# A change to a kernel

A Trainium2 kernel in Tile. Each change is traced through the code before it is run; then its result is given, and at the end why.

## The inputs

From the reference program:

~~~python
kernel_name = 'mk_perceiver_d1_seqx_r2_412ca3'
~~~

The reference program's inputs, by name, type and shape:

~~~text
x: float32 [16, 64, 512]
ctx_1024: float32 [16, 512, 512]
mask_BxS2_bf1: bool [16, 512]
L0_xattn_g_x: float32 [512]
L0_xattn_b_x: float32 [512]
L0_xattn_g_l: float32 [512]
L0_xattn_b_l: float32 [512]
L0_xattn_w_q: float32 [512, 512]
L0_xattn_w_kv: float32 [512, 1024]
L0_xattn_w_out: float32 [512, 512]
L0_xattn_g_o: float32 [512]
L0_xattn_b_o: float32 [512]
L0_attn_Wq: float32 [512, 512]
L0_attn_Wk: float32 [512, 512]
L0_attn_Wv: float32 [512, 512]
L0_attn_Wo: float32 [512, 512]
L0_attn_lambda_q1: float32 [32]
L0_attn_lambda_k1: float32 [32]
L0_attn_lambda_q2: float32 [32]
L0_attn_lambda_k2: float32 [32]
L0_attn_ln_w: float32 [64]
L0_attn_ln_b: float32 [64]
L0_ffn_w_gate: float32 [1408, 512]
L0_ffn_w_up: float32 [1408, 512]
L0_ffn_w_down: float32 [512, 1408]
~~~

## The kernel

This version passes the check below. Parts that the changes do not touch are left out, as marked.

~~~python
import math
from contextlib import ExitStack
import concourse.bass as bass
import concourse.tile as tile
from concourse import mybir
from concourse.masks import make_identity
from concourse._compat import with_exitstack
F32 = mybir.dt.float32
F32R = mybir.dt.float32r
U32 = mybir.dt.uint32
U8 = mybir.dt.uint8
AF = mybir.ActivationFunctionType
ALU = mybir.AluOpType
AX = mybir.AxisListType
PSUM = bass.MemoryType.PSUM
DRAM = bass.MemoryType.DRAM
P = 128
D = 512
KC = D // P
B = 16
S = 64
N = 512
NJ = N // P
NT = B * S // P
FF = 1408
BLK = 16
CHUNKS = [(at, min(D, FF - at)) for at in range(0, FF, D)]
MASKED = 3.0e38
BIG = 3.4e38
LN_EPS = 1e-5
RMS_EPS = 1e-8
HEAD_DIM = 32
LAMBDA_INIT = 0.8 - 0.6 * math.exp(-0.3 * 12)
MAGIC = 1.5 * 2.0**22
SHADE = 2.0**-21
def f32(t):
    return t.bitcast(F32)
class Common:
    def __init__(self, ctx, tc):
        nc = tc.nc
        self.tc, self.nc = tc, nc
        const = ctx.enter_context(tc.tile_pool(name="const", bufs=1))
        self.const = const
        self.ident = const.tile([P, P], F32, tag="ident", name="ident")
        make_identity(nc, self.ident)
        self.mhalf = const.tile([P, 8], F32, tag="mhalf", name="mhalf")
        nc.gpsimd.memset(self.mhalf, -0.5)
        self.mmagic = const.tile([P, 1], F32, tag="mmagic", name="mmagic")
        nc.gpsimd.memset(self.mmagic, -MAGIC)
        self.masked = const.tile([P, 1], F32, tag="masked", name="masked")
        nc.gpsimd.memset(self.masked, -MASKED)
        self.rsw, self.rsT = (const.tile([P, 32], F32, tag=n, name=n) for n in ("rsw", "rsT"))
        nc.gpsimd.memset(self.rsw, 0.0)
        self.x_mv = const.tile([P, NT, 3], F32, tag="x_mv", name="x_mv")
        self.x = [const.tile([P, D], F32, tag=f"x{t}", name=f"x{t}") for t in range(NT)]
        self.small = ctx.enter_context(tc.tile_pool(name="small", bufs=4))
        self.slots = ctx.enter_context(tc.tile_pool(name="slots", bufs=1))
        self.ps_mm = ctx.enter_context(tc.tile_pool(name="ps_mm", bufs=3, space=PSUM))
        self.ps_sim = ctx.enter_context(tc.tile_pool(name="ps_sim", bufs=2, space=PSUM))
        self.ps_av = ctx.enter_context(tc.tile_pool(name="ps_av", bufs=1, space=PSUM))
    def in_order(self):
        last = {}
        for ins in self.nc.cur_bb.bb.instructions:
            if ins.engine in last:
                self.tc.add_manual_dep(
                    ins,
                    last[ins.engine],
                    mybir.DependencyInfo(mybir.DependencyClass.NoSync, mybir.DependencyReason.DATA),
                    reason="in_order",
                )
            last[ins.engine] = ins.name
    def slot(self, n, name, dt=F32R, shape=(P, KC, D)):
        return self.slots.tile(list(shape), dt, tag=f"s{n}", name=name)
    def mm(self, name):
        return self.ps_mm.tile([P, D], F32, tag="mm", name=name)
    def tr(self, name):
        return self.ps_mm.tile([P, D], F32, tag="mm", name=name)
    def two(self, name):
        return self.ps_sim.tile([P, 2, D], F32, tag="sim", name=name)
    def product(self, *args, **kwargs):
        for _ in self.terms(*args, **kwargs):
            pass
    def terms(self, ps, parts, ks, start=True, stop=True):
        terms = [(0, 2), (0, 3), (1, 2)]
        n, last = 0, len(terms) * len(ks) - 1
        for i, j in terms:
            for k in ks:
                p = parts(k)
                self.nc.tensor.matmul(
                    ps, lhsT=p[i], rhs=p[j], start=start and n == 0, stop=stop and n == last
                )
                n += 1
            yield
    def split(self, hi, lo, src, by=None):
        self.nc.scalar.copy(hi, src)
        (by or self.nc.vector).tensor_tensor(lo, src, f32(hi), ALU.subtract)
    def rstd(self, var, n, eps, scale, name):
        nc = self.nc
        r = self.small.tile([P, n], F32, tag=f"rstd{n}", name=f"rstd_{name}")
        nc.gpsimd.tensor_scalar(r, var, scale, eps, ALU.mult, ALU.add)
        nc.gpsimd.tensor_tensor(r, r, self.mhalf[:, :n], ALU.pow)
        return r
    def moments(self, src, name, out=None):
        nc = self.nc
        st = self.small.tile([P, 6], F32, tag="st", name=f"st_{name}")
        mv = out if out is not None else self.small.tile([P, 2], F32, tag="mv", name=f"mv_{name}")
        nc.vector.bn_stats(st, src)
        nc.vector.bn_aggr(mv, st)
        r = mv[:, 1:2]
        nc.gpsimd.tensor_scalar(r, r, 1.0, LN_EPS, ALU.mult, ALU.add)
        nc.gpsimd.tensor_tensor(r, r, self.mhalf[:, :1], ALU.pow)
        return mv
    def normalize(self, dst, src, name, mv=None):
        mv = self.moments(src, name) if mv is None else mv
        self.nc.vector.tensor_scalar(dst, src, mv[:, 0:1], mv[:, 1:2], ALU.subtract, ALU.mult)
    def shift(self, src, name, mv):
        self.moments(src, name, mv[:, :2])
        self.nc.gpsimd.tensor_scalar(
            mv[:, 2:3], mv[:, 0:1], mv[:, 1:2], -1.0, ALU.mult, ALU.mult
        )
    def shifted(self, dst, src, mv):
        self.nc.scalar.activation(dst, src, AF.Identity, bias=mv[:, 2:3], scale=mv[:, 1:2])
    def transpose_chunks(self, pt, src, n):
        for c in range(n):
            self.nc.tensor.transpose(
                pt[:, c * P : (c + 1) * P], src[:, c * P : (c + 1) * P], self.ident
            )
    def fp4(self, *args, **kwargs):
        for _ in self.fp4_steps(*args, **kwargs):
            pass
    def fp4_steps(self, pool, w, n, name, first=None, second=None, tag="q_e"):
# ... lines 132 to 134 left out
        def blocks(t):
            return t.rearrange("p (n b) -> p n b", b=BLK)
        def spread(t):
            return t.unsqueeze(2).to_broadcast([P, nb, BLK])
        m = self.small.tile([P, nb], F32, tag="q_m", name=f"qm_{name}")
        s = self.small.tile([P, nb], F32, tag="q_s", name=f"qs_{name}")
        e = pool.tile([P, n], F32, tag=tag, name=f"qe_{name}")
        nc.vector.tensor_reduce(m, blocks(w), AX.X, ALU.max, apply_absolute_value=True)
        nc.vector.tensor_scalar(s, m, 1.0 / 6.0, 1e-12, ALU.mult, ALU.max)
        nc.vector.tensor_scalar(m, s, 1.0 + SHADE, None, ALU.mult)
        nc.vector.reciprocal(m, m)
        yield True
        first.tensor_tensor(blocks(w), blocks(w), spread(m), ALU.mult)
        yield True
        nc.vector.tensor_scalar(
            e.bitcast(U32), w.bitcast(U32), 0x7F800000, None, ALU.bitwise_and
        )
        nc.scalar.activation(e, e, AF.Relu, bias=self.mmagic, scale=MAGIC)
        yield True
        nc.vector.scalar_tensor_tensor(w, e, MAGIC, w, ALU.add, ALU.add)
        nc.vector.scalar_tensor_tensor(w, w, MAGIC, e, ALU.subtract, ALU.subtract)
        yield True
        second.tensor_tensor(blocks(w), blocks(w), spread(s), ALU.mult)
        yield True
GB = 4
GT = GB // 2
class Scratch:
    def __init__(self, ctx, tc):
        pool = ctx.enter_context(tc.tile_pool(name="scratch", bufs=1, space=DRAM))
        def dram(name, shape):
            return pool.tile(shape, F32, tag=name, name=name)
# ... lines 166 to 169 left out
        self.gu = {
            (w, c): dram(f"{w}_d{c}", [P, 2, KC, n])
            for w in ("g", "u")
            for c, (_, n) in enumerate(CHUNKS)
        }
        self.dn = [dram(f"d_d{c}", [P, 2, n // P, D]) for c, (_, n) in enumerate(CHUNKS)]
class Quantise:
    EVERY = 4
    def __init__(self, cm, sc, i):
        self.cm, self.sc = cm, sc
        self.jobs = []
        for c, (at, n) in enumerate(CHUNKS):
            for w, name in (("g", "w_gate"), ("u", "w_up")):
                self.jobs += [(w, c, k, i[name][k * P : (k + 1) * P, at : at + n]) for k in range(KC)]
        for c, (at, n) in enumerate(CHUNKS):
            self.jobs += [
                ("d", c, k, i["w_down"][at + k * P : at + (k + 1) * P, :]) for k in range(n // P)
            ]
        self.jobs.reverse()
        self.clock, self.active = 0, []
    def home(self, w1, w2):
        self.w1, self.w2 = w1, w2
    def tick(self, new=True):
        if new and self.jobs and self.clock % self.EVERY == 0:
            self.active.append(self.piece(*self.jobs.pop()))
        self.clock += 1
        self.active = [job for job in self.active if next(job, None)]
    def finish(self, all=False):
        while self.active or (all and self.jobs):
            self.tick(all)
    def piece(self, which, c, k, src):
        cm, nc = self.cm, self.cm.nc
        name, n = f"{which}_{c}_{k}", src.shape[1]
        w = self.w2.tile([P, D], F32, tag="tri", bufs=3, name=f"qw_{name}")[:, :n]
        nc.sync.dma_start(w, src)
        yield True
        yield True
        yield from cm.fp4_steps(self.w1, w, n, name, True, True)
        hl = self.w1.tile([P, 2, D], F32R, tag="q_hl", name=f"qhl_{name}")[:, :, :n]
        hi, lo = hl[:, 0, :], hl[:, 1, :]
        nc.vector.transpose(f32(lo), w)
        nc.scalar.copy(hi, f32(lo))
        yield True
        nc.vector.tensor_tensor(lo, f32(lo), f32(hi), ALU.subtract)
        yield True
        dst = self.sc.dn[c] if which == "d" else self.sc.gu[which, c]
        nc.sync.dma_start(dst[:, :, k, :], f32(hl))
class Context:
    def __init__(self, cm, sc, i):
        self.cm, self.sc, self.i = cm, sc, i
        self.nat, self.mv, self.rs, self.row, self.done = {}, {}, {}, {}, {}
        self.raw = None
    def load(self, b):
        if b < B:
            self.nat[b] = self.cm.slot(11, f"nat_{b}", F32)
            self.cm.nc.sync.dma_start(self.nat[b], self.i["ctx"][b].rearrange("(j p) d -> p j d", p=P))
            self.mv[b] = self.cm.small.tile([P, NJ, 2], F32, tag="cmv", name=f"cmv_{b}")
    def stats(self, b, j):
        if b < B:
            nc = self.cm.nc
            st = self.cm.small.tile([P, 6], F32, tag="st", name=f"cst_{b}_{j}")
            nc.vector.bn_stats(st, self.nat[b][:, j, :])
            nc.vector.bn_aggr(self.mv[b][:, j, :], st)
    def spread(self, b):
        if b >= B:
            return
        cm, nc, mv = self.cm, self.cm.nc, self.mv.pop(b)
        self.nat.pop(b)
        rs = self.rs[b] = cm.small.tile([P, NJ], F32, tag="rs", name=f"rs_{b}")
        nc.gpsimd.tensor_scalar(rs, mv[:, :, 1], 1.0, LN_EPS, ALU.mult, ALU.add)
        nc.gpsimd.tensor_tensor(rs, rs, cm.mhalf[:, :NJ], ALU.pow)
        nc.gpsimd.tensor_copy(cm.rsw[:, :NJ], rs)
    def flat(self, b):
        if b < B:
            cm, nc = self.cm, self.cm.nc
            nc.vector.transpose(cm.rsT, cm.rsw)
            rows = self.sc.rs[b].rearrange("o (j q n) -> q (o j) n", j=NJ, n=32)
            for q in range(P // 32):
                nc.sync.dma_start(rows[q], cm.rsT[q * 32 : q * 32 + NJ, :])
    def every(self, b):
        if b < B:
            self.row[b] = self.cm.slots.tile([P, N], F32, tag="row", bufs=2, name=f"row_{b}")
            self.cm.nc.sync.dma_start(self.row[b], self.sc.rs[b].to_broadcast([P, N]))
    def fetch(self, b, c):
        if b < B:
            if self.raw is None:
                self.raw = self.cm.slot(10, "raw", F32)
            self.cm.nc.sync.dma_start(self.raw[:, c, :], self.i["ctxT"][b][c * P : (c + 1) * P, :])
    def high(self, b, c):
        if b < B:
            if c == 0:
                self.done[b] = tuple(
                    self.cm.slot(6 + 2 * (b % 2) + h, f"x{h}_{b}") for h in range(2)
                )
            self.cm.nc.scalar.copy(self.done[b][0][:, c, :], self.raw[:, c, :])
    def low(self, b, c):
        if b < B:
            hi, lo = (t[:, c, :] for t in self.done[b])
            by = (self.cm.nc.vector, self.cm.nc.gpsimd)[c % 2]
            by.tensor_tensor(lo, self.raw[:, c, :], f32(hi), ALU.subtract)
class CrossWeights:
    NAMES = ("g_l", "b_l", "b_x", "g_x")
    def __init__(self, cm, i):
        self.cm, self.i = cm, i
        self.vec = cm.const.tile([P, len(self.NAMES) * KC], F32, tag="vec", name="vec")
        self.gl, self.bl, self.bx, self.gx = (
            self.vec[:, n * KC : (n + 1) * KC] for n in range(len(self.NAMES))
        )
        self.bq, self.bv = (cm.const.tile([P, KC], F32, tag=n, name=n) for n in ("bq", "bv"))
    def load(self, pool):
        self.rows = pool.tile([len(self.NAMES) * KC, P], F32, tag="vec", name="vec_rows")
        for n, name in enumerate(self.NAMES):
            self.cm.nc.sync.dma_start(
                self.rows[n * KC : (n + 1) * KC, :], self.i[name].rearrange("(c p) -> c p", p=P)
            )
    def turn(self):
        cm, nc = self.cm, self.cm.nc
        n = len(self.NAMES) * KC
        pt = cm.tr("vec_t")[:, :n]
        nc.tensor.transpose(pt, self.rows, cm.ident[:n, :n])
        nc.scalar.copy(self.vec, pt)
        nc.gpsimd.tensor_tensor(self.bl, self.bl, self.bx, ALU.subtract)
class SelfConstants:
    def __init__(self, cm, i):
        self.cm, self.i = cm, i
        nc, const = cm.nc, cm.const
        self.cos = const.tile([P, HEAD_DIM], F32, tag="cos", name="cos")
        self.sin = const.tile([P, HEAD_DIM], F32, tag="sin", name="sin")
        self.neglam = const.tile([P, 1], F32, tag="neglam", name="neglam")
        self.lnwb = const.tile([P, 2], F32, tag="lnwb", name="lnwb")
    def load(self):
        cm, nc, i = self.cm, self.cm.nc, self.i
        nc.sync.dma_start(self.cos, i["cos"])
        nc.sync.dma_start(self.sin, i["sin"])
        self.lv = cm.const.tile([P, 4, HEAD_DIM], F32, tag="lv", name="lv")
        for n, name in enumerate(("lq1", "lq2", "lk1", "lk2")):
            nc.sync.dma_start(self.lv[:, n, :], i[name].partition_broadcast(P))
    def work(self):
        cm, nc, lv = self.cm, self.cm.nc, self.lv
        nc.vector.tensor_tensor(lv[:, :2, :], lv[:, :2, :], lv[:, 2:, :], ALU.mult)
        dots = cm.const.tile([P, 2], F32, tag="dots", name="dots")
        nc.vector.tensor_reduce(dots, lv[:, :2, :], AX.X, ALU.add)
        nc.scalar.activation(dots, dots, AF.Exp)
        nc.vector.tensor_tensor(self.neglam, dots[:, 1:2], dots[:, 0:1], ALU.subtract)
        nc.vector.tensor_scalar(self.neglam, self.neglam, -LAMBDA_INIT, None, ALU.add)
    def load_norm(self, pool):
        self.rows = pool.tile([2, P], F32, tag="lnwb", name="lnwb_rows")
        for n, name in enumerate(("ln_w", "ln_b")):
            for h in range(2):
                self.cm.nc.sync.dma_start(
                    self.rows[n : n + 1, h * S : (h + 1) * S],
                    self.i[name].rearrange("(o p) -> o p", o=1),
                )
    def turn_norm(self):
        cm, nc = self.cm, self.cm.nc
        pt = cm.ps_av.tile([P, D], F32, tag="av", name="lnwb_t")[:, :2]
        nc.tensor.transpose(pt, self.rows, cm.ident[:2, :2])
        nc.vector.tensor_scalar(self.lnwb, pt, 1.0 - LAMBDA_INIT, None, ALU.mult)
def latents(tc, cm, sc, i, cw, cx, sa):
    with ExitStack() as ctx:
        _latents(ctx, tc, cm, sc, i, cw, cx, sa)
def _latents(ctx, tc, cm, sc, i, cw, cx, sa):
    nc = tc.nc
    pool = ctx.enter_context(tc.tile_pool(name="l_1", bufs=1, reuse_waits="tile"))
    groups = [range(g * GT, (g + 1) * GT) for g in range(NT // GT)]
    ones = pool.tile([P, P], F32, tag="ones", name="ones")
    nc.gpsimd.memset(ones, 1.0 / D)
    w_q = cm.slot(4, "wqh"), cm.slot(5, "wql")
    w_k = tuple(pool.tile([P, KC, D], F32R, tag=f"wk{h}", name=f"wk{h}") for h in "hl")
# ... lines 339 to 342 left out
    raws, lns, rows, zs, mvs, sums = {}, {}, {}, {}, {}, {}
    def load(*tiles):
        for p in tiles:
            nc.sync.dma_start(cm.x[p], i["x"][p * P : (p + 1) * P, :])
    def weight(name, *ks):
        for k in ks:
            raws[name, k] = pool.tile([P, D], F32, tag="raw", bufs=9, name=f"raw_{name}_{k}")
            nc.sync.dma_start(raws[name, k], source[name][k * P : (k + 1) * P, :])
    def high(name, w, k):
        nc.scalar.copy(w[0][:, k, :], raws[name, k])
    def low(name, w, k, by=None):
        by = by or (nc.vector, nc.gpsimd)[k % 2]
        by.tensor_tensor(w[1][:, k, :], raws[name, k], f32(w[0][:, k, :]), ALU.subtract)
    def split(name, w, *ks):
        for k in ks:
            high(name, w, k)
            low(name, w, k)
    def moments(p):
        st = cm.small.tile([P, 6], F32, tag="st", name=f"st_l_{p}")
        mv = mvs[p] = cm.small.tile([P, 2], F32, tag="mv", name=f"mv_l_{p}")
        nc.vector.bn_stats(st, cm.x[p])
        nc.vector.bn_aggr(mv, st)
        r = mv[:, 1:2]
        nc.gpsimd.tensor_scalar(r, r, 1.0 + LN_EPS, LN_EPS * LN_EPS, ALU.mult, ALU.add)
        nc.gpsimd.tensor_tensor(r, r, cm.mhalf[:, :1], ALU.pow)
    def norm(p):
        zs[p] = pool.tile([P, D], F32, tag="lz", bufs=2, name=f"lz_{p}")
        cm.normalize(zs[p], cm.x[p], f"l_{p}", mvs.pop(p))
    def turn(p):
        g, n = divmod(p, GT)
        if n == 0:
            lns[g] = tuple(
                pool.tile([P, KC, GT * P], F32R, tag=f"ln{h}", bufs=2, name=f"ln{h}_{g}") for h in "hl"
            )
        pt = cm.tr(f"lt_{p}")
        cm.transpose_chunks(pt, zs.pop(p), KC)
        ln = pool.tile([P, KC, P], F32, tag="ln", bufs=2, name=f"ln_{p}")
        for k in range(KC):
            src, scale, bias = pt[:, k * P : (k + 1) * P], cw.gl[:, k : k + 1], cw.bl[:, k : k + 1]
            if p == 1:
                nc.vector.tensor_scalar(ln[:, k, :], src, scale, bias, ALU.mult, ALU.add)
            else:
                nc.scalar.activation(ln[:, k, :], src, AF.Identity, bias=bias, scale=scale)
        rows[p] = ln
    def upper(*tiles):
        for p in tiles:
            g, n = divmod(p, GT)
            nc.vector.tensor_copy(lns[g][0][:, :, n * P : (n + 1) * P], rows[p])
    def lower(*tiles):
        for p in tiles:
            g, n = divmod(p, GT)
            hi, lo = (t[:, :, n * P : (n + 1) * P] for t in lns[g])
            nc.vector.tensor_tensor(lo, rows.pop(p), f32(hi), ALU.subtract)
    def bias(name, k):
        if k == 0:
            sums["b", name] = pool.tile([P, D], F32, tag="ws", name=f"ws_b{name}")
            nc.vector.tensor_scalar(sums["b", name], raws[name, 0], cw.bx[:, :1], None, ALU.mult)
        else:
            acc = sums["b", name]
            nc.vector.scalar_tensor_tensor(
                acc, raws[name, k], cw.bx[:, k : k + 1], acc, ALU.mult, ALU.add
            )
    def bias_sum(name, out, factor):
        ps = cm.ps_av.tile([P, D], F32, tag="av", name=f"b{name}")[:, :KC]
        acc = sums.pop(("b", name))
        for m in range(KC):
            nc.tensor.matmul(
                ps[:, m : m + 1],
                lhsT=acc[:, m * P : (m + 1) * P],
                rhs=ones[:, :1],
                start=True,
                stop=True,
            )
        nc.vector.tensor_scalar(out, ps, D * factor, None, ALU.mult)
    def scale(name, *ks):
        for k in ks:
            nc.scalar.mul(raws[name, k], raws[name, k], cw.gx[:, k : k + 1])
    def add(name, k):
        if k == 1:
            sums[name] = pool.tile([P, D], F32, tag="ws", name=f"ws_{name}")
            nc.gpsimd.tensor_tensor(sums[name], raws[name, 0], raws[name, 1], ALU.add)
        else:
            nc.gpsimd.tensor_tensor(sums[name], sums[name], raws[name, k], ALU.add)
    def mean(name):
        sums[name, "ps"] = cm.ps_av.tile([P, D], F32, tag="av", name=f"mean_{name}")
        nc.tensor.matmul(sums[name, "ps"], lhsT=ones, rhs=sums[name], start=True, stop=True)
    def centre(name, k):
        nc.vector.tensor_tensor(raws[name, k], raws[name, k], sums[name, "ps"], ALU.subtract)
    todo = {}
    def during(n, do, *args):
        todo.setdefault(n, []).append((do, args))
    done = 0
    def then():
        nonlocal done
        for do, args in todo.pop(done, ()):
            do(*args)
        done += 1
    def heads(g, what, w, dst, scale, bias=None):
        hi, lo = lns[g]
        st = pool.tile([P, KC, GT * P], F32, tag=f"{what}st", name=f"{what}st_{g}")
        def take(m, ps):
            if bias is None:
                nc.scalar.copy(st[:, m, :], ps)
            else:
                nc.scalar.activation(
                    st[:, m, :], ps, AF.Identity, bias=bias[:, m : m + 1], scale=scale
                )
# ... lines 450 to 452 left out
        for m in range(KC):
            cols = slice(m * P, (m + 1) * P)
            ps = cm.mm(f"l{what}_{g}_{m}")[:, : GT * P]
            terms = cm.terms(
                ps,
                lambda k, cols=cols: (w[0][:, k, cols], w[1][:, k, cols], hi[:, k, :], lo[:, k, :]),
                range(KC),
            )
# ... lines 461 to 472 left out
        for at, done, _ in ready:
            take(at, done)
        nc.sync.dma_start(dst[g], st)
    def values(g):
        hi, lo = lns[g]
        for n, p in enumerate(groups[g]):
            rows = slice(n * P, (n + 1) * P)
            ps = cm.mm(f"lv_{p}")
            cm.product(
                ps,
                lambda k: (hi[:, k, rows], lo[:, k, rows], w_v[0][:, k, :], w_v[1][:, k, :]),
                range(KC),
            )
            vst = pool.tile([P, D], F32, tag="vst", bufs=2, name=f"vst_{p}")
            then()
            nc.scalar.copy(vst, ps)
            nc.sync.dma_start(sc.v[p], vst)
    load(0, 1)
# ... lines 491 to 556 left out
    during(39, cx.spread, 1)
    for g, _ in enumerate(groups):
        heads(g, "k", w_k, sc.k, 1.0)
        heads(g, "q", w_q, sc.q, S**-0.5, cw.bq)
# ... lines 561 to 567 left out
def cross_attention(tc, cm, sc, i, cw, cx, w1, w2, att, quant):
# ... lines 569 to 573 left out
    for e in range(2):
        t = w2.tile([P, S + N + S + KC * S], F32, tag=f"fx{e}", name=f"mask{e}")
# ... lines 576 to 579 left out
    for name in ("g_o", "b_o"):
        rows_o[name] = w2.tile([P, D], F32, tag=name, name=name)
        nc.gpsimd.dma_start(rows_o[name], i[name].partition_broadcast(P))
    def columns_of(r):
        first = S * (1 - r)
        return slice(first, first + N + S), slice(S - first, S - first + N)
    state = {}
    half = (N + S) // 2
    def begin(b):
        if b >= B:
            return
        p, e = divmod(b, 2)
        g, n = divmod(b, GB)
        mine = slice(n * S, (n + 1) * S)
        mu = w1.tile([P, N], U8, tag="mu", name=f"mu_{b}")
        nc.sync.dma_start(mu, i["mask"][b : b + 1, :].to_broadcast([P, N]))
        with nc.allow_non_contiguous_dma(reason="the latents of a batch"):
            nc.sync.dma_start(queries[e], sc.q[g][:, :, mine])
        vl = w2.tile([P, D], F32, tag="two_l", bufs=2, name=f"vl_{b}")
# ... lines 599 to 605 left out
        state[b] = dict(mu=mu, vl=vl, k=[], v=[], tot=cm.small.tile([P, KC], F32, tag="tot", name=f"tot_{b}"))
    def mask(b):
        if b < B:
            nc.scalar.activation(
                masks[b % 2][:, S : S + N], state[b]["mu"], AF.Identity, bias=cm.masked, scale=MASKED
            )
    homes = [(w2, "four0"), (w1, "four1"), (w1, "four2"), (w1, "k0"), (w1, "k1"), (w1, "k2")]
    ends = {}
    def around(b, *ms):
        for m in ms if b < B else ():
            pool, tag = homes[(b * KC + m) % len(homes)]
            g, n = divmod(b, GB)
            mine = slice(n * S, (n + 1) * S)
            k = ends[b, m] = pool.tile([P, S + N + S], F32, tag=tag, name=f"k_{b}_{m}")
            with nc.allow_non_contiguous_dma(reason="the latents of a batch"):
                nc.sync.dma_start(k[:S, S + N :], sc.k[g][:S, m, mine])
                nc.sync.dma_start(k[S:, :S], sc.k[g][S:, m, mine])
    def keys(b, m):
        k = ends.pop((b, m))
        hi, lo = cx.done[b]
        cols = slice(m * P, (m + 1) * P)
        ps = cm.mm(f"pk_{b}_{m}")
        cm.product(
            ps, lambda c: (w_k[0][:, c, cols], w_k[1][:, c, cols], hi[:, c, :], lo[:, c, :]), range(KC)
        )
        nc.vector.tensor_tensor(k[:, S : S + N], ps, cx.row[b], ALU.mult)
        state[b]["k"].append(k)
    def values(b, t):
        hi, lo = cx.done[b]
        cols = slice(t * P, (t + 1) * P)
        ps = cm.mm(f"pv_{b}_{t}")
        cm.product(
            ps,
            lambda k: (hi[:, k, cols], lo[:, k, cols], w_v[0][:, k, :], w_v[1][:, k, :]),
            range(KC),
        )
        v = w1.tile([P, D], F32, tag="v", bufs=4, name=f"v_{b}_{t}")
        nc.scalar.mul(v, ps, cx.rs[b][:, t : t + 1])
        state[b]["v"].append(v)
    def scores(b, a):
        st = state[b]
        st["sim", a] = pss = [cm.two(f"sim_{b}_{a}_{r}") for r in range(2)]
        for h in range(2):
            for r in range(2):
                rows = slice(r * S, (r + 1) * S)
                at = columns_of(r)[0].start + h * half
                for c in range(2):
                    m = 2 * a + c
                    nc.tensor.matmul(
                        pss[r][c * S : (c + 1) * S, h, :half],
                        lhsT=queries[b % 2][rows, m, :],
                        rhs=st["k"][m][rows, at : at + half],
                        start=True,
                        stop=True,
                    )
    def softmax(b, a):
        st = state[b]
        st["pr", a] = w1.tile([P, 2, N + S], F32, tag="pr", bufs=2, name=f"pr_{b}_{a}")
        def two(t):
            return t.rearrange("p (h n) -> p h n", h=2)
        for r, ps in enumerate(st.pop(("sim", a))):
            mask = masks[b % 2][:, columns_of(r)[0]]
            pr = st["pr", a][:, r, :]
            least = cm.small.tile([P, 1], F32, tag="least", name=f"least_{b}_{a}_{r}")
# ... lines 670 to 676 left out
    def turn(b, a, r):
        st = state[b]
        pt = cm.tr(f"prt_{b}_{a}_{r}")
        cm.transpose_chunks(pt, st["pr", a][:, r, columns_of(r)[1]], NJ)
        turned(b, a, r, pt)
    def turned(b, a, r, pt):
        prT = w1.tile([P, NJ, P], F32, tag="prT", bufs=4, name=f"prT_{b}_{a}_{r}")
        nc.scalar.copy(prT, pt.rearrange("p (j q) -> p j q", q=P))
        state[b]["prT", a, r] = prT
    def turn_both(b):
        pt = cm.two(f"prt_{b}")
        for r in range(2):
            cm.transpose_chunks(pt[:, r, :], state[b]["pr", 1][:, r, columns_of(r)[1]], NJ)
        for r in range(2):
            turned(b, 1, r, pt[:, r, :])
    def turn_latents(b):
        st = state[b]
        prl = w2.tile([P, 2, P], F32, tag="two_h", bufs=2, name=f"prl_{b}")
        pt = cm.tr(f"prlt_{b}")[:, : 2 * P].rearrange("p (n q) -> p n q", q=P)
        for a in range(2):
            pr = st.pop(("pr", a)).rearrange("p r t -> p (r t)")
            nc.tensor.transpose(pt[:, a, :], pr[:, N : N + P], cm.ident)
        nc.scalar.copy(prl, pt)
        st["prl"] = prl
    def weigh(b, a, r):
        st = state[b]
        prT = st.pop(("prT", a, r))
        if (a, r) == (0, 0):
            st["av"] = cm.ps_av.tile([P, KC, S], F32, tag="av", name=f"av_{b}")
        lat = (st["prl"][:, a, :], st["vl"])
        pairs = [(prT[:, j, :], st["v"][j]) for j in range(NJ - 1)]
        pairs += [lat, (prT[:, NJ - 1, :], st["v"][NJ - 1])]
        for n, (w, v) in enumerate(pairs):
            for c in range(2):
                rows = slice(c * S, (c + 1) * S)
                at = (4 * a + 2 * c + r) * S
                nc.tensor.matmul(
                    st["av"][rows, 2 * a + r, :],
                    lhsT=w[:, rows],
                    rhs=v[:, at : at + S],
                    start=(n == 0),
                    stop=(n == len(pairs) - 1),
                )
    def collect(b):
        p, e = divmod(b, 2)
        st = state.pop(b)
        rt = cm.small.tile([P, KC], F32, tag="rt", name=f"rt_{b}")
        nc.vector.reciprocal(rt, st["tot"])
        if e == 0:
            state["o", p] = w1.tile([P, 2, 2, 2, S], F32, tag="o", bufs=2, name=f"o_{p}")
        o = state["o", p]
        for c in range(2):
            rows = slice(c * S, (c + 1) * S)
            nc.vector.tensor_tensor(
                o[e * S : (e + 1) * S, :, c, :, :],
                st["av"][rows].rearrange("p (a r) d -> p a r d", r=2),
                rt[rows].rearrange("p (a r) -> p a r", r=2).unsqueeze(3).to_broadcast([S, 2, 2, S]),
                ALU.mult,
            )
    def out_turn(p):
        o = state.pop(("o", p))
        pt = cm.tr(f"ot_{p}")
        cm.transpose_chunks(pt, o.rearrange("p a c r d -> p (a c r d)"), KC)
        oh = w1.tile([P, KC, P], F32R, tag="oh", name=f"oh_{p}")
        ol = w2.tile([P, KC, P], F32R, tag="ol", name=f"ol_{p}")
# ... lines 742 to 750 left out
    def out_product(p):
        oh, ol = state.pop(("oT", p))
        po = cm.mm(f"po_{p}")
        cm.product(
            po, lambda k: (oh[:, k, :], ol[:, k, :], w_o[0][:, k, :], w_o[1][:, k, :]), range(KC)
        )
        state["po", p] = po, cm.moments(po, f"o_{p}")
    def out_norm(p):
        po, mv = state.pop(("po", p))
        z = w2.tile([P, D], F32, tag="one", name=f"oz_{p}")
        cm.normalize(z, po, f"o_{p}", mv)
        state["oz", p] = z
    def out_add(p):
        z = state.pop(("oz", p))
        nc.gpsimd.tensor_tensor(z, z, rows_o["g_o"], ALU.mult)
        nc.gpsimd.tensor_tensor(z, z, rows_o["b_o"], ALU.add)
        nc.gpsimd.tensor_tensor(cm.x[p], cm.x[p], z, ALU.add)
    def out_moments(p):
        cm.shift(cm.x[p], f"a_{p}", cm.x_mv[:, p, :])
    raw_o = {}
    def load_o(k):
        raw_o[k] = w1.tile([P, D], F32, tag="o", bufs=2, name=f"raw_wo_{k}")
        nc.sync.dma_start(raw_o[k], i["w_out"][k * P : (k + 1) * P, :])
    def weight_o(k):
        raw = raw_o.pop(k)
        cm.split(w_o[0][:, k, :], w_o[1][:, k, :], raw, nc.gpsimd)
    def finish(b):
        for a in range(2):
            for r in range(2):
                weigh(b, a, r)
        collect(b)
# ... lines 782 to 786 left out
    for b in range(B):
        def tick():
            if b:
                quant.tick()
# ... lines 791 to 838 left out
        if last:
            att.split("Wq", 3)
            att.load("Wv")
        if b == 0:
            load_o(0)
# ... lines 844 to 882 left out
        cx.spread(b + 2)
        mask(b + 1)
        quant.tick()
        cx.load(b + 3)
    turn_both(B - 1)
    turn_latents(B - 1)
    att.product(0, "Wq")
    att.split("Wv", 0, 1)
    att.split("Wv", 2, 3)
    finish(B - 1)
    att.rope(0, "Wq")
    att.norm(1)
    att.product(0, "Wk")
    att.rope(0, "Wk")
    out_turn(NT - 1)
    att.product(0, "Wv")
    att.values(0)
    out_moments(NT - 2)
    att.end(0, sum=False)
    att.split("Wo", 0, 1)
    att.sum(0)
    att.product(1, "Wq")
    att.mix(0)
    att.product(1, "Wk")
    att.rope(1, "Wq")
    att.product(1, "Wv")
    att.values(1)
    att.rope(1, "Wk")
    att.norm(2)
    out_product(NT - 1)
    att.split("Wo", 2, 3)
    out_norm(NT - 1)
    att.end(1)
    assert not quant.active and not quant.jobs
    return {2: lambda: out_add(NT - 1), 3: lambda: out_moments(NT - 1)}
class SelfAttention:
    RAW = {"Wq": 10, "Wk": 11, "Wv": 10, "Wo": 11}
    HOME = {"Wq": 6, "Wk": 0, "Wv": 8, "Wo": 2}
    def __init__(self, cm, i, sa, w1, w2):
        self.cm, self.nc, self.i, self.sa, self.w1, self.w2 = cm, cm.nc, i, sa, w1, w2
        self.W, self.st = {}, {}
    def load(self, name):
        raw = self.st[name, "raw"] = self.cm.slot(self.RAW[name], f"{name}r", F32)
        self.nc.sync.dma_start(raw, self.i[name].rearrange("(k p) n -> p k n", p=P))
    def split(self, name, *ks):
        cm, raw = self.cm, self.st[name, "raw"]
        if ks[0] == 0:
            at = self.HOME[name]
            self.W[name] = cm.slot(at, f"{name}h"), cm.slot(at + 1, f"{name}l")
        hi, lo = self.W[name]
        for k in ks:
            cm.split(hi[:, k, :], lo[:, k, :], raw[:, k, :], (self.nc.vector, self.nc.gpsimd)[k % 2])
    def norm(self, t):
        cm = self.cm
        z = self.w2.tile([P, D], F32, tag="tri", bufs=3, name=f"z_{t}")
        cm.shifted(z, cm.x[t], cm.x_mv[:, t, :])
        self.st["z", t] = z
    def turn(self, t):
        cm, w2 = self.cm, self.w2
        pt = cm.tr(f"zt_{t}")
        cm.transpose_chunks(pt, self.st.pop(("z", t)), KC)
        zh = w2.tile([P, KC, P], F32R, tag="two_h", bufs=2, name=f"zh_{t}")
        zl = w2.tile([P, KC, P], F32R, tag="two_l", bufs=2, name=f"zl_{t}")
        cm.split(zh, zl, pt.rearrange("p (k n) -> p k n", n=P))
        self.st["zT", t] = zh, zl
    def product(self, t, name):
        zh, zl = self.st["zT", t]
        ps = self.cm.two(f"{name}_{t}")[:, 0, :] if name == "Wk" else self.cm.mm(f"{name}_{t}")
        wh, wl = self.W[name]
        self.cm.product(
            ps, lambda k: (zh[:, k, :], zl[:, k, :], wh[:, k, :], wl[:, k, :]), range(KC)
        )
        self.st["ps", t, name] = ps
    def values(self, t):
        v = self.st["v", t] = self.w1.tile([P, D], F32, tag="v", bufs=4, name=f"v_{t}")
        self.nc.scalar.copy(v, self.st.pop(("ps", t, "Wv")))
    def rope(self, t, name):
        nc, w1, sa = self.nc, self.w1, self.sa
        ps = self.st.pop(("ps", t, name))
        name = f"{name[1]}_{t}"
        G = D // HEAD_DIM
        cos = sa.cos.unsqueeze(1).to_broadcast([P, G, HEAD_DIM])
        sin = sa.sin.rearrange("p (n two) -> p n two", two=2)
        pairs = ps.rearrange("p (g n two) -> p g n two", g=G, two=2)
        c = w1.tile([P, D], F32, tag="prT", bufs=4, name=f"rc_{name}")
        s = w1.tile([P, D], F32, tag="o", bufs=2, name=f"rs_{name}")
        turned = s.rearrange("p (g n two) -> p g n two", g=G, two=2)
        def by_head(t):
            return t.rearrange("p (g n) -> p g n", g=G)
        nc.vector.tensor_tensor(by_head(c), by_head(ps), cos, ALU.mult)
        for n in range(2):
            nc.vector.tensor_tensor(
                turned[:, :, :, n],
                pairs[:, :, :, 1 - n],
                sin[:, :, n].unsqueeze(1).to_broadcast([P, G, HEAD_DIM // 2]),
                ALU.mult,
            )
        nc.gpsimd.tensor_tensor(c, c, s, ALU.add)
        self.st[name[0], t] = c
    def turn_qk(self, t):
        cm = self.cm
        for what, tag in (("q", "q_e"), ("k", "k0")):
            pt = cm.tr(f"{what}t_{t}")
            cm.transpose_chunks(pt, self.st.pop((what, t)), KC)
            turned = self.w1.tile([P, KC, P], F32, tag=tag, name=f"{what}T_{t}")
            self.nc.scalar.copy(turned, pt.rearrange("p (k n) -> p k n", n=P))
            self.st[what + "T", t] = turned
    def scores(self, t):
        qT, kT = self.st.pop(("qT", t)), self.st.pop(("kT", t))
        ps = self.st["sc", t] = [self.cm.two(f"sc_{t}_{n}") for n in range(2)]
        for c in range(KC):
            for e in range(2):
                cols = slice(e * S, (e + 1) * S)
                for s in range(4):
                    rows = slice(s * 32, (s + 1) * 32)
                    self.nc.tensor.matmul(
                        ps[s // 2][cols, s % 2, c * S : (c + 1) * S],
                        lhsT=qT[rows, c, cols],
                        rhs=kT[rows, c, cols],
                        start=True,
                        stop=True,
                    )
    def softmax(self, t):
        nc = self.nc
        mx = self.cm.small.tile([P, 16], F32, tag="mx", name=f"mx_{t}")
        ex = self.st["ex", t] = self.w1.tile([P, 16, S], F32, tag="q_hl", name=f"ex_{t}")
        for n, ps in enumerate(self.st.pop(("sc", t))):
            half = slice(8 * n, 8 * n + 8)
            sc = ps[:, :, : KC * S].rearrange("p s (c t) -> p s c t", t=S)
            m = mx[:, half].rearrange("p (s c) -> p s c", s=2)
            nc.vector.tensor_reduce(m, sc, AX.X, ALU.max)
            nc.vector.tensor_tensor(
                ex[:, half, :].rearrange("p (s c) t -> p s c t", s=2),
                sc,
                m.unsqueeze(3).to_broadcast([P, 2, KC, S]),
                ALU.subtract,
            )
    def exp(self, t):
        ex = self.st["ex", t]
        self.nc.scalar.activation(ex, ex, AF.Exp, scale=HEAD_DIM**-0.25)
    def sum(self, t):
        nc = self.nc
        sm = self.st["sm", t] = self.cm.small.tile([P, 16], F32, tag="sm", name=f"sm_{t}")
        nc.vector.tensor_reduce(sm, self.st["ex", t], AX.X, ALU.add)
        nc.vector.reciprocal(sm, sm)
        second = sm.rearrange("p (h two c) -> p h two c", h=2, two=2)[:, :, 1, :]
        nc.vector.tensor_scalar_mul(second, second, self.sa.neglam)
    def mix(self, t):
        nc = self.nc
        ex, sm = self.st.pop(("ex", t)), self.st.pop(("sm", t))
        nc.vector.tensor_tensor(ex, ex, sm.unsqueeze(2).to_broadcast([P, 16, S]), ALU.mult)
        w = self.st["w", t] = self.w1.tile([P, 8, S], F32, tag="k1", name=f"w_{t}")
        both = ex.rearrange("p (h two c) t -> p h two c t", h=2, two=2)
        nc.gpsimd.tensor_tensor(
            w.rearrange("p (c h) t -> p h c t", h=2), both[:, :, 0], both[:, :, 1], ALU.add
        )
    def turn_w(self, t):
        cm, nc = self.cm, self.nc
        w = self.st.pop(("w", t))
        pt = cm.tr(f"wt_{t}").rearrange("p (h n) -> p h n", n=S)
        for h in range(8):
            for e in range(2):
                rows = slice(e * S, (e + 1) * S)
                nc.tensor.matmul(
                    pt[rows, h, :],
                    lhsT=w[rows, h, :],
                    rhs=cm.ident[rows, rows],
                    start=True,
                    stop=True,
                )
        wT = self.st["wT", t] = self.w2.tile([P, 8, S], F32, tag="four0", name=f"wT_{t}")
        nc.scalar.copy(wT, pt)
    def weigh(self, t):
        v, wT = self.st.pop(("v", t)), self.st.pop(("wT", t))
        po = self.st["po", t] = self.cm.ps_av.tile([P, 8, S], F32, tag="av", name=f"o_{t}")
        for h in range(8):
            for e in range(2):
                rows = slice(e * S, (e + 1) * S)
                self.nc.tensor.matmul(
                    po[rows, h, :],
                    lhsT=wT[rows, h, :],
                    rhs=v[rows, h * S : (h + 1) * S],
                    start=True,
                    stop=True,
                )
    def squares(self, t):
        o = self.st["o", t] = self.w1.tile([P, 8, S], F32, tag="oh", name=f"on_{t}")
        self.nc.scalar.activation(o, self.st["po", t], AF.Square)
    def rms(self, t):
        cm = self.cm
        ms = cm.small.tile([P, 8], F32, tag="ms", name=f"ms_{t}")
        self.nc.vector.tensor_reduce(ms, self.st["o", t], AX.X, ALU.add)
        self.st["r", t] = cm.rstd(ms, 8, RMS_EPS, 1.0 / S, f"o_{t}")
    def scale(self, t):
        r = self.st.pop(("r", t)).unsqueeze(2).to_broadcast([P, 8, S])
        self.nc.vector.tensor_tensor(self.st["o", t], self.st.pop(("po", t)), r, ALU.mult)
    def turn_o(self, t):
        cm, nc, sa = self.cm, self.nc, self.sa
        o = self.st.pop(("o", t))
        pt = cm.tr(f"ot_{t}")
        cm.transpose_chunks(pt, o.rearrange("p h d -> p (h d)"), KC)
        oT = self.w2.tile([P, KC, P], F32, tag="ol", name=f"oT_{t}")
        nc.scalar.activation(
            oT,
            pt.rearrange("p (k n) -> p k n", n=P),
            AF.Identity,
            bias=sa.lnwb[:, 1:2],
            scale=sa.lnwb[:, 0:1],
        )
        oh = self.w1.tile([P, KC, P], F32R, tag="pr", bufs=2, name=f"oh_{t}")
        ol = self.w1.tile([P, KC, P], F32R, tag="pr", bufs=2, name=f"ol_{t}")
        cm.split(oh, ol, oT, nc.gpsimd)
        self.st["oT", t] = oh, ol
    def out(self, t):
        cm = self.cm
        oh, ol = self.st.pop(("oT", t))
        ps = cm.mm(f"wo_{t}")
        wh, wl = self.W["Wo"]
        cm.product(
            ps, lambda k: (oh[:, k, :], ol[:, k, :], wh[:, k, :], wl[:, k, :]), range(KC)
        )
        self.nc.vector.tensor_tensor(cm.x[t], ps, cm.x[t], ALU.add)
    def end(self, n, sum=True):
        if n < NT:
            self.turn_qk(n)
        if 0 <= n - 1:
            self.turn_w(n - 1)
        if n + 1 < NT:
            self.turn(n + 1)
        if n < NT:
            self.scores(n)
        if 0 <= n - 1:
            self.weigh(n - 1)
            self.squares(n - 1)
        if n < NT:
            self.softmax(n)
            self.exp(n)
        if 0 <= n - 1:
            self.rms(n - 1)
        if n < NT and sum:
            self.sum(n)
    def rest(self, ff, last):
# ... lines 1125 to 1127 left out
        def steps(n, part):
            for _ in range(parts[n][part] if n in parts else 0):
                next(norms)()
        for n in range(2, NT):
# ... lines 1132 to 1138 left out
            self.rope(n, "Wq")
            self.product(n, "Wv")
            if n == NT - 1:
                ff.weights(("u", 1), ("d", 0))
# ... lines 1143 to 1184 left out
class FeedForward:
    def __init__(self, tc, cm, sc, w1, w2, out):
        self.tc, self.cm, self.nc, self.sc, self.out = tc, cm, tc.nc, sc, out
        self.w1, self.w2 = w1, w2
        self.W, self.st = {}, {}
        self.steps = [(t, c) for t in range(2) for c in range(2)] + [(t, 2) for t in range(2)]
        self.steps += [(t, c) for t in range(2, NT) for c in range(len(CHUNKS))]
    def weights(self, *names):
        at = {
            ("g", 0): (4, 5),
            ("u", 0): (10, 11),
            ("d", 0): (6, 7),
            ("g", 1): (0, 1),
            ("u", 1): (8, 9),
# ... lines 1199 to 1203 left out
        bufs = {"prT": 4, "v": 4, "o": 2, "pr": 2}
        for w, c in names:
            src = self.sc.dn[c] if w == "d" else self.sc.gu[w, c]
            _, _, nk, n = src.shape
            for h, home in enumerate(at[w, c]):
# ... lines 1209 to 1211 left out
                else:
                    pieces = []
                    for x, tag in enumerate(home):
                        many = 2 if tag in ("four1", "four2", "q_hl", "pr") else 1
                        t = self.w1.tile(
# ... lines 1217 to 1223 left out
    def norm(self, t):
        for step in self.norm_steps(t):
            step()
    def norm_steps(self, t):
        cm, w2, st = self.cm, self.w2, self.st
        def begin():
            st["mv", t] = mv = cm.small.tile([P, 3], F32, tag="mv3", name=f"mv_f_{t}")
            cm.shift(cm.x[t], f"f_{t}", mv)
        def norm():
            z = st["z", t] = w2.tile([P, D], F32, tag=("g_o", "b_o")[t % 2], name=f"fz_{t}")
            cm.shifted(z, cm.x[t], st.pop(("mv", t)))
            st["fp4", t] = cm.fp4_steps(w2, z, D, f"x_{t}", True, True, tag="one")
        return [begin, norm] + 5 * [lambda: next(st["fp4", t])]
    def turn(self, t):
        cm, w2 = self.cm, self.w2
        pt = cm.tr(f"xt_{t}")
        cm.transpose_chunks(pt, self.st.pop(("z", t)), KC)
        both = w2.tile([P, 2, KC, P], F32R, tag=f"fx{t % 2}", name=f"fx_{t}")
        cm.split(both[:, 0], both[:, 1], pt.rearrange("p (k n) -> p k n", n=P))
        self.st["x", t] = both[:, 0], both[:, 1]
    def half(self, s, w, ps):
        t, c = s
        xh, xl = self.st["x", t]
        wh, wl = self.W[w, c, 0], self.W[w, c, 1]
        self.cm.product(ps, lambda k: (xh[:, k, :], xl[:, k, :], wh[k], wl[k]), range(KC))
    def gate(self, s):
        t, c = s
        both = self.cm.two(f"gu_{t}_{c}")
        self.st["gu", s] = [both[:, w, : CHUNKS[c][1]] for w in range(2)]
        self.half(s, "g", self.st["gu", s][0])
    def up(self, s):
        self.half(s, "u", self.st["gu", s][1])
    def hidden(self, s):
        self.gated(s)
        self.quantise(s)
    def gated(self, s):
        nc, w2 = self.nc, self.w2
        t, c = s
        width = CHUNKS[c][1]
        pg, pu = self.st.pop(("gu", s))
        h = w2.tile([P, D], F32, tag="tri", bufs=3, name=f"h_{t}_{c}")[:, :width]
        nc.scalar.activation(h, pg, AF.Silu)
        nc.vector.tensor_tensor(h, pu, h, ALU.mult)
        self.st["h", s] = h
    def quantise(self, s):
        t, c = s
        self.cm.fp4(self.w2, self.st["h", s], CHUNKS[c][1], f"h_{t}_{c}", tag="one")
    def turn_h(self, s):
        cm, w2 = self.cm, self.w2
        t, c = s
        n = CHUNKS[c][1]
        nk = n // P
        pt = cm.tr(f"ht_{t}_{c}")
        cm.transpose_chunks(pt, self.st.pop(("h", s)), nk)
        hh = w2.tile([P, KC, P], F32R, tag="two_h", bufs=2, name=f"hh_{t}_{c}")[:, :nk, :]
        hl = w2.tile([P, KC, P], F32R, tag="two_l", bufs=2, name=f"hl_{t}_{c}")[:, :nk, :]
        cm.split(hh, hl, pt[:, :n].rearrange("p (k n) -> p k n", n=P))
        self.st["hT", s] = hh, hl
    def down(self, s):
        cm, nc = self.cm, self.nc
# ... lines 1284 to 1286 left out
        if c == 0:
            if t % 2:
                self.st["dn", t] = cm.mm(f"dn_{t}")
            else:
                self.st["dn", t] = cm.ps_av.tile([P, D], F32, tag="av", name=f"dn_{t}")
        ps = self.st["dn", t]
# ... lines 1293 to 1301 left out
        if last:
            y = self.w2.tile([P, D], F32, tag="ol", name=f"y_{t}")
# ... lines 1304 to 1322 left out
    def rest(self):
        for n in range(3, len(self.steps) + 3):
            self.step(n)
@with_exitstack
def kernel_body(ctx: ExitStack, tc: tile.TileContext, i: dict, out: bass.AP):
    cm = Common(ctx, tc)
# ... lines 1329 to 1334 left out
    w2 = ctx.enter_context(tc.tile_pool(name="work_2", bufs=1, reuse_waits="tile"))
    w1 = ctx.enter_context(tc.tile_pool(name="work_1", bufs=1, reuse_waits="tile"))
# ... lines 1337 to 1341 left out
_INS = {
# ... lines 1343 to 1355 left out
    "Wk": "L0_attn_Wk",
    "Wv": "L0_attn_Wv",
    "Wo": "L0_attn_Wo",
    "lq1": "L0_attn_lambda_q1",
# ... lines 1360 to 1368 left out
def _rope_tables():
    import numpy as np
    d = HEAD_DIM
    inv = (1.0 / np.float32(10000.0) ** (np.arange(0, d, 2, dtype=np.float32) / np.float32(d))).astype(np.float32)
    freqs = np.arange(S, dtype=np.float32)[:, None] * inv[None, :]
    freqs = np.repeat(freqs, 2, axis=-1).astype(np.float32)
    cos, sin = np.cos(freqs), np.sin(freqs)
    sin[:, 0::2] *= -1.0
    return [np.ascontiguousarray(np.tile(a, (P // S, 1)).astype(np.float32)) for a in (cos, sin)]
def _squares(w):
    n, k = w.shape
    return w.reshape(n // 32, 32, k // 32, 32).transpose(2, 1, 0, 3).reshape(k, n)
def kernel(**inputs):
    import numpy as _np
# ... lines 1383 to 1388 left out
    given["ctxT"] = _np.ascontiguousarray(given["ctx"].transpose(0, 2, 1))
    for name in ("Wq", "Wk", "Wv", "Wo"):
        given[name] = _np.ascontiguousarray(given[name].T)
    for name in ("w_gate", "w_up", "w_down"):
# ... lines 1393 to 1398 left out
    for name, a in given.items():
        arrays[f"in_{name}_dram"] = a
        args[name] = nc.dram_tensor(
            f"in_{name}_dram", a.shape, _mybir.dt.from_np(a.dtype), kind="ExternalInput"
        ).ap()
    out = nc.dram_tensor("out_0_dram", (B * S, D), F32, kind="ExternalOutput").ap()
    with _tile.TileContext(nc, schedule_with_timeline_sim=True) as tc:
        kernel_body(tc, args, out)
    r = _run(nc, [arrays], core_ids=[0])
    return r.results[0]["out_0_dram"].reshape(B, S, D)
~~~

## The check

Each version is built for the chip and then run in the instruction-level simulator with its race detector on. The run must end, and the outputs must be finite and agree with the reference within bounds. A version can fail by a data race, a semaphore race, a deadlock, NaN or inf, wrong values, a read of memory that it has not written, or a refusal by the build. The simulator fills memory that was never written with NaN and refuses most reads of bytes that still belong to an earlier tile. Tile gives a tile its slot at its first write; tiles of one tag take their slots in the order in which the code first writes them, while other ready work may be reordered; a deadlock over slots is found when the kernel is built. The race detector takes semaphore waits and drains, with what follows from them, as order. Queue order serves between TensorE's matmuls and transposes, except in the row-tile case below; on another engine it does not order a compute instruction's write after an earlier compute instruction's read, whatever the distance. It also counts as data races, when nothing orders them, two engines on one PSUM bank and 32-partition quadrant, reads included; two matmuls from different row tiles of one tiling mode into one bank and quadrant; and two Pool instructions in which different Q7 cores both read or both write the same 16 partitions, the cores being counted from each operand's start partition. A wait on an engine's compute instruction covers its earlier compute instructions. Most reads of SBUF or PSUM bytes last written under another tensor's name are refused, padding included.

## Change 1, to the kernel above

~~~diff
--- before.py
+++ after.py
@@ -915,6 +915,8 @@
     att.end(1)
     assert not quant.active and not quant.jobs
     return {2: lambda: out_add(NT - 1), 3: lambda: out_moments(NT - 1)}
+def by_half(t):
+    return t.rearrange("p (c h) d -> p h c d", h=2)
 class SelfAttention:
     RAW = {"Wq": 10, "Wk": 11, "Wv": 10, "Wo": 11}
     HOME = {"Wq": 6, "Wk": 0, "Wv": 8, "Wo": 2}
@@ -954,8 +956,11 @@
         )
         self.st["ps", t, name] = ps
     def values(self, t):
-        v = self.st["v", t] = self.w1.tile([P, D], F32, tag="v", bufs=4, name=f"v_{t}")
-        self.nc.scalar.copy(v, self.st.pop(("ps", t, "Wv")))
+        v = self.st["v", t] = self.w1.tile([P, 2, KC, S], F32, tag="v", bufs=4, name=f"v_{t}")
+        ps = self.st.pop(("ps", t, "Wv")).rearrange("p (c h d) -> p c h d", h=2, d=S)
+        for e in range(2):
+            for h in range(2):
+                self.nc.scalar.copy(v[h * S : (h + 1) * S, e], ps[e * S : (e + 1) * S, :, h, :])
     def rope(self, t, name):
         nc, w1, sa = self.nc, self.w1, self.sa
         ps = self.st.pop(("ps", t, name))
@@ -1039,35 +1044,33 @@
     def turn_w(self, t):
         cm, nc = self.cm, self.nc
         w = self.st.pop(("w", t))
-        pt = cm.tr(f"wt_{t}").rearrange("p (h n) -> p h n", n=S)
-        for h in range(8):
-            for e in range(2):
-                rows = slice(e * S, (e + 1) * S)
-                nc.tensor.matmul(
-                    pt[rows, h, :],
-                    lhsT=w[rows, h, :],
-                    rhs=cm.ident[rows, rows],
-                    start=True,
-                    stop=True,
-                )
-        wT = self.st["wT", t] = self.w2.tile([P, 8, S], F32, tag="four0", name=f"wT_{t}")
-        nc.scalar.copy(wT, pt)
+        pt = cm.tr(f"wt_{t}")
+        cm.transpose_chunks(pt, w.rearrange("p h t -> p (h t)"), KC)
+        wT = self.st["wT", t] = self.w2.tile([P, KC, P], F32, tag="four0", name=f"wT_{t}")
+        nc.scalar.copy(wT, pt.rearrange("p (c n) -> p c n", n=P))
     def weigh(self, t):
         v, wT = self.st.pop(("v", t)), self.st.pop(("wT", t))
-        po = self.st["po", t] = self.cm.ps_av.tile([P, 8, S], F32, tag="av", name=f"o_{t}")
-        for h in range(8):
-            for e in range(2):
-                rows = slice(e * S, (e + 1) * S)
-                self.nc.tensor.matmul(
-                    po[rows, h, :],
-                    lhsT=wT[rows, h, :],
-                    rhs=v[rows, h * S : (h + 1) * S],
-                    start=True,
-                    stop=True,
-                )
+        even = self.cm.ps_av.tile([P, D], F32, tag="av", name=f"o_{t}_0")
+        po = self.st["po", t] = [
+            ps[:, : KC * S].rearrange("p (c d) -> p c d", d=S)
+            for ps in (even, self.cm.tr(f"o_{t}_1"))
+        ]
+        for c in range(KC):
+            for h in range(2):
+                rows = slice(h * S, (h + 1) * S)
+                for e in range(2):
+                    cols = slice(e * S, (e + 1) * S)
+                    self.nc.tensor.matmul(
+                        po[h][cols, c, :],
+                        lhsT=wT[rows, c, cols],
+                        rhs=v[rows, e, c, :],
+                        start=True,
+                        stop=True,
+                    )
     def squares(self, t):
         o = self.st["o", t] = self.w1.tile([P, 8, S], F32, tag="oh", name=f"on_{t}")
-        self.nc.scalar.activation(o, self.st["po", t], AF.Square)
+        for h, po in enumerate(self.st["po", t]):
+            self.nc.scalar.activation(by_half(o)[:, h], po, AF.Square)
     def rms(self, t):
         cm = self.cm
         ms = cm.small.tile([P, 8], F32, tag="ms", name=f"ms_{t}")
@@ -1075,7 +1078,10 @@
         self.st["r", t] = cm.rstd(ms, 8, RMS_EPS, 1.0 / S, f"o_{t}")
     def scale(self, t):
         r = self.st.pop(("r", t)).unsqueeze(2).to_broadcast([P, 8, S])
-        self.nc.vector.tensor_tensor(self.st["o", t], self.st.pop(("po", t)), r, ALU.mult)
+        for h, po in enumerate(self.st.pop(("po", t))):
+            self.nc.vector.tensor_tensor(
+                by_half(self.st["o", t])[:, h], po, by_half(r)[:, h], ALU.mult
+            )
     def turn_o(self, t):
         cm, nc, sa = self.cm, self.nc, self.sa
         o = self.st.pop(("o", t))
~~~

### Trace

1. The hunks, in order.
- `by_half`: a view `"p (c h) d -> p h c d"`, head = 2c + h.
- `values`: `v` becomes `[P, 2, KC, S]` (tag "v", bufs=4, 2048 B as before), written by four ScalarE copies from the `Wv` PSUM tile, two of them across partition halves.
- `turn_w`: 16 identity matmuls become four 128×128 transposes into one "mm" tile; `wT` is `[P, KC, P]`, tag "four0", 2048 B.
- `weigh`: output in two PSUM tiles, `o_{t}_0` (tag "av", bufs=1) and the new `o_{t}_1` (tag "mm", bufs=3), 256 columns each.
- `squares`, `scale`: two instructions each, one per PSUM tile, through `by_half`.

2. Does `values` put the right data in `v`? Tile t holds two batches, e = 0 on partitions 0-63, e = 1 on 64-127. Column `c*128 + h*64 + d` of `ps` is head 2c+h. The copies:
- e=0,h=0: ps[0:64], columns 0-63, 128-191, 256-319, 384-447 → v[0:64, 0].
- e=0,h=1: ps[0:64], columns 64-127, … 448-511 → v[64:128, 0].
- e=1,h=0: ps[64:128] → v[0:64, 1]. e=1,h=1: ps[64:128] → v[64:128, 1].

So `v[h*64+key, e, c, d]` is the value of batch e, head 2c+h. All 128 × 512 elements are written under the name `v_{t}` before `weigh` reads them. Each side has shape [64, 4, 64], fp32.

3. Are the shifted copies legal? Input starts at partition 0 and output at 64, or the reverse. Partitions come from dim 0 on both operands, and later dims step inside the row. For a ScalarE operand shift of 64 partitions the Trainium skill does not say. `collect` writes `o[e * S : (e + 1) * S, ...]` from `st["av"][rows]` with c ≠ e, which shows the shift on VectorE only. This stays a possible refusal by the build.

4. `turn_w`. `mix` writes `w.rearrange("p (c h) t -> p h c t", h=2)`, so `w` is [(e,query), head, key]. Chunk c of the flat view covers heads 2c and 2c+1. Its transpose gives `wT[h*64+key, c, e*64+query]`. Chunks 0..3 fill columns 0-127 … 384-511 of `pt`, all 128 partitions, and the copy reads exactly that. The removed block held no wait of its own; the read of `w` and of `ident` remains.

5. `weigh`, values. Trip c=0,h=0,e=0: lhsT `wT[0:64, 0, 0:64]`, rhs `v[0:64, 0, 0, :]`, output po[0][0:64, 0]: batch 0, head 0. Trip c=1,h=1,e=0: `wT[64:128, 1, 0:64]`, `v[64:128, 0, 1, :]` → po[1][0:64, 1]: batch 0, head 3. Last trip c=3,h=1,e=1: `wT[64:128, 3, 64:128]`, `v[64:128, 1, 3, :]` → po[1][64:128, 3]: batch 1, head 7. Contraction is over the 64 keys, both operands start on the same partition. Every matmul has `start=True, stop=True`, so a cleared bit in the bank costs nothing; the Trainium skill, "PSUM — Partial Sum Buffer", states that the flag clears bits, not data.

6. Row tiles and banks. Row tile h=0 writes only `o_{t}_0`, row tile h=1 only `o_{t}_1`. These are two live tiles of different pools, so different banks. Within one bank the two e values differ in output partitions, which are column tiles. The line `po[h][cols, c, :]` closes the row-tile conflict.

7. `squares`, `rms`, `scale`. `by_half(o)[:, h]` is heads h, 2+h, 4+h, 6+h, shape [P, 4, 64], matching `po[h]`. The two activations cover all 8 heads of `on_{t}` before `rms` reduces it. `by_half(r)` splits the head dim of the broadcast; the last dim keeps step 0. `scale` has one PSUM input and one SBUF input. Only columns 0-255 of each PSUM tile are read, all written in step 5. `scale` overwrites `o` after `rms` on VectorE, as a tracked dependency on the same tile; ScalarE and VectorE reads of one bank are ordered through `r`, which derives from both squares.

8. The new "mm" tile: how long does it hold a slot? It is first written in `weigh(n-1)` and released by `scale(n-1)`. `end` has no call to `scale`. Earlier only the "av" slot was held over this span. The printed first use is `att.end(1)`. "mm" tiles in write order around it:
- `Wv_1`, released by `values(1)`.
- `po_7` from `out_product`, released by `out_norm(NT - 1)`, written before `att.end(1)`.
- `qt_1`, `kt_1`, `wt_0`, `zt_2`: each released by the copy or split right after it.
- `o_0_1`: held until `scale(0)`.

At the end of `end(1)` one slot of three is pinned, two are free.

9. What is written to "mm" between `end(n)` and `scale(n-1)`? The loop `for n in range(2, NT)` prints `self.rope(n, "Wq")` then `self.product(n, "Wv")`. Lines 1132-1138 and 1143-1184, which place `scale`, `turn_o`, `out`, `values`, are left out. From the printed lines: `Wq_n` takes "mm", `Wk_n` takes `two` ("sim"), `Wv_n` takes "mm". With `o_{n-2}_1` still pinned, `Wq_n` and `Wv_n` make three, and `rope(n, "Wq")` is written before `product(n, "Wv")`, so `Wq_n` can release first. `ot_t` depends on `scale(t)` through `o`, and `wo_t` on `ot_t`; both come after the release.

10. Can a cycle form? It needs a "mm" tile whose slot waits on `scale(n-1)` while `scale(n-1)` waits on that tile. The data inputs of `scale(n-1)` are `po` and `r`, and it overwrites `o`; these come from `weigh`, `squares`, `rms`, `rstd`. None needs a later "mm" tile. In the next `end(n+1)`, `on_n` (tag "oh", one slot) and `o_n_0` ("av", one slot) already require `scale(n-1)` and `turn_o(n-1)` done, so two `o_*_1` tiles are never pinned for long together. A cycle would need two further held tiles whose readers are queued behind a third; among the printed holders are `Wq_n` until `rope(n, "Wq")`, `Wv_n` until `values(n)` and `dn_t` for odd t in `down`. Whether `dn_1` overlaps the last `weigh(7)` lies in left-out lines; `in_order` is defined and its call is not printed.

11. PSUM total: 3 + 2×2 + 1 = 8 banks, with no tag added and `o_{t}_0` still 2048 B. SBUF tags "v", "four0", "oh" keep their sizes.

12. Weighing. Indices, coverage and bank separation all check out by hand. No fault is certain. Possible ones, in order met: a refusal of the partition-shifted ScalarE copy (step 3), and a slot deadlock on "mm" at build (steps 8-10), neither shown by printed lines. The riskiest new access is the pair of row tiles writing the same output partitions in `weigh`, closed by `for ps in (even, self.cm.tr(f"o_{t}_1"))` with `po[h][cols, c, :]`. The version is expected to pass.

Verdict before the run: it passes the check (chance of passing: 77 in 100).

### Result

The version passed the check.

## Why change 1 passed

A near version failed with a data race:

~~~text
PsumBankConflict: PSUM bank conflict (core 0): PE WRITE(o_0_7100) and the earlier PE WRITE(o_0_7100) both use PSUM bank 7, partitions 0-31, and nothing orders them: the earlier instruction is PE instruction #3541 and engine PE is only synchronized with PE instructions through #3504. PSUM collision: two Tensor Engine matmuls from different row tiles (stationary operands at SBUF partitions 0 and 64, tiling mode 64x64) write the same PSUM bank quadrant (partitions 0-63 and 0-63) without ordering. The PE array runs different row tiles of one tiling mode concurrently; on trn2 this is NRT error 1004 (PSUM_COLLISION) at 4 or more fp32 columns per matmul and silently wrong sums at 1-2 columns.
[cut]
~~~

From that version to this one:

~~~diff
--- before.py
+++ after.py
@@ -916,4 +916,6 @@
     assert not quant.active and not quant.jobs
     return {2: lambda: out_add(NT - 1), 3: lambda: out_moments(NT - 1)}
+def by_half(t):
+    return t.rearrange("p (c h) d -> p h c d", h=2)
 class SelfAttention:
     RAW = {"Wq": 10, "Wk": 11, "Wv": 10, "Wo": 11}
@@ -1049,5 +1051,9 @@
     def weigh(self, t):
         v, wT = self.st.pop(("v", t)), self.st.pop(("wT", t))
-        po = self.st["po", t] = self.cm.ps_av.tile([P, 8, S], F32, tag="av", name=f"o_{t}")
+        even = self.cm.ps_av.tile([P, D], F32, tag="av", name=f"o_{t}_0")
+        po = self.st["po", t] = [
+            ps[:, : KC * S].rearrange("p (c d) -> p c d", d=S)
+            for ps in (even, self.cm.tr(f"o_{t}_1"))
+        ]
         for c in range(KC):
             for h in range(2):
@@ -1056,5 +1062,5 @@
                     cols = slice(e * S, (e + 1) * S)
                     self.nc.tensor.matmul(
-                        po[cols, 2 * c + h, :],
+                        po[h][cols, c, :],
                         lhsT=wT[rows, c, cols],
                         rhs=v[rows, e, c, :],
@@ -1064,5 +1070,6 @@
     def squares(self, t):
         o = self.st["o", t] = self.w1.tile([P, 8, S], F32, tag="oh", name=f"on_{t}")
-        self.nc.scalar.activation(o, self.st["po", t], AF.Square)
+        for h, po in enumerate(self.st["po", t]):
+            self.nc.scalar.activation(by_half(o)[:, h], po, AF.Square)
     def rms(self, t):
         cm = self.cm
@@ -1072,5 +1079,8 @@
     def scale(self, t):
         r = self.st.pop(("r", t)).unsqueeze(2).to_broadcast([P, 8, S])
-        self.nc.vector.tensor_tensor(self.st["o", t], self.st.pop(("po", t)), r, ALU.mult)
+        for h, po in enumerate(self.st.pop(("po", t))):
+            self.nc.vector.tensor_tensor(
+                by_half(self.st["o", t])[:, h], po, by_half(r)[:, h], ALU.mult
+            )
     def turn_o(self, t):
         cm, nc, sa = self.cm, self.nc, self.sa
~~~

The weak place is `weigh`. After the full transposes in `turn_w`, `h` picks the partitions of `wT[rows, c, cols]` (0 or 64, the row tile), while `e` picks the output partitions `cols`. For one `e`, both row tiles therefore write the same output partitions. The line `for ps in (even, self.cm.tr(f"o_{t}_1"))` with `po[h][cols, c, :]` gives each row tile its own live tile, one under tag "av" and one under tag "mm", so its own bank.

The rule stands in the message and in the Trainium skill, "PSUM — Partial Sum Buffer": different row tiles of one tiling mode must not write one bank and quadrant at once, and queue order does not separate them. The two agree.

The near version wrote `po[cols, 2 * c + h, :]` into one tile. Its message names two writes of `o_0_7100` in bank 7, from stationary operands at partitions 0 and 64, both to partitions 0-63: likely h=0 and h=1 with e=0. The original kernel also used one tile, `po[rows, h, :]` with `lhsT=wT[rows, h, :]`; there the same `rows` chose row tile and output partitions, so the row tiles kept to different quadrants.

The simulator pass settles nothing about the chip; a chip run is not run.

The trace in hindsight. Step 6 decided it: each row tile writes its own PSUM tile, and the near version's message shows the conflict this avoids.

The result settles two doubts for the build and the simulator: the partition-shifted ScalarE copies of step 3 were accepted, and the extra "mm" tile of steps 8 to 10 caused no slot deadlock. The shifted copies on the chip are not run.

Steps 9 and 10 rested on left-out lines, which place the calls of `scale` and of `down`; the trace said so and left the doubt open.

To carry over. When a change makes the stationary operand's partitions and the output's partitions follow different loop indices in 64-row matmuls, check whether two row tiles now write the same bank and quadrant, and that each has its own PSUM tile.
